# A change to a kernel

A Trainium2 kernel in Tile for eight cores. Each change is traced through the code before it is run; then its result is given, and at the end why.

## The inputs

From the reference program:

~~~python
kernel_name = 'mk_seq_preln_d1_jaxref_r8_8492e7'
~~~

The reference program's inputs, by name, type and shape, before any split over the cores:

~~~text
L0_attn_x: bfloat16 [2, 1024, 128]
L0_attn_h_filter: bfloat16 [4, 128]
L0_attn_g_filter: bfloat16 [4, 128]
L0_attn_h_synth: bfloat16 [4, 128]
L0_attn_g_synth: bfloat16 [4, 128]
L0_attn_norm_gamma: bfloat16 [128]
L0_attn_norm_beta: bfloat16 [128]
L0_ffn_gate_w: bfloat16 [16, 128]
L0_ffn_up_w: bfloat16 [16, 512, 128]
L0_ffn_up_b: bfloat16 [16, 512]
L0_ffn_gw: bfloat16 [16, 512, 128]
L0_ffn_gb: bfloat16 [16, 512]
L0_ffn_down_w: bfloat16 [16, 128, 512]
L0_ffn_down_b: bfloat16 [16, 128]
L0_ffn_sh_gate_w: bfloat16 [256, 128]
L0_ffn_sh_up_w: bfloat16 [256, 128]
L0_ffn_sh_down_w: bfloat16 [128, 256]
~~~

## The kernel

This version passes the check below. Parts that the changes do not touch are left out, as marked.

~~~python
import concourse.bass as bass
from concourse import mybir
F32 = mybir.dt.float32
F16 = mybir.dt.float16
BF16 = mybir.dt.bfloat16
I32 = mybir.dt.int32
ALU = mybir.AluOpType
ACT = mybir.ActivationFunctionType
G8 = [list(range(8))]
LN_EPS = 1e-5
ATT_EPS = 1e-6
CAP = 256
WARM = dict(wa=8, wb=0, wd=0, we=1, wf=2, wg=2, wi=6, wk=4, wl=1, ws0=1, ws1=5, ws2=4, wq=0, wp=1)
NPASS = 3
BIG = 4096
def input_shard_spec():
    e8 = ("core_a", "core_b", "hbm")
    return {
        "L0_attn_x": ("core_a", None, None),
        "L0_ffn_up_w": (e8, None, None),
        "L0_ffn_up_b": (e8, None),
        "L0_ffn_gw": (e8, None, None),
        "L0_ffn_gb": (e8, None),
        "L0_ffn_down_w": (e8, None, None),
        "L0_ffn_down_b": (e8, None),
    }
def kernel(tc, ins, outs):
    nc = tc.nc
    with tc.manual_schedule():
        _body(tc, nc, ins, outs[0])
def _body(tc, nc, ins, out):
    V, S, P, T = nc.vector, nc.scalar, nc.gpsimd, nc.tensor
    x = ins["L0_attn_x"]
    ds = bass.ds
# ... lines 35 to 38 left out
    ):
        def ct(shape, dt, name):
            return cp.tile(shape, dt, name=name)
        def wt(shape, dt, name):
            return wp.tile(shape, dt, name=name)
        def ps1(shape, name, dt=F32):
            return pp.tile(shape, dt, name=name, tag="one", bufs=4)
# ... lines 46 to 50 left out
        V.memset(dz[:], 0.0)
        def warm(key, full):
            n = full.shape[-1]
            for i in range(WARM.get(key, 0)):
                T.matmul(full, lhsT=dz[:, 0:128], rhs=dz[:, 0:n], start=True, stop=True)
# ... lines 56 to 88 left out
        nc.sync.dma_start(out=shd[:], in_=ins["L0_ffn_sh_down_w"][:, :])
        def iota(shape, pattern, name, dt=F32, base=0, cm=0):
            t_ = ct(shape, dt, name)
            P.iota(t_[:], pattern=pattern, base=base, channel_multiplier=cm, allow_small_or_imprecise_dtypes=True)
            return t_
        irow = iota([128, 128], [[1, 128]], "irow")
        pcol = iota([128, 1], [[0, 1]], "pcol", cm=1)
        pi = iota([128, 2], [[0, 2]], "pi", dt=I32, cm=1)
        i8 = iota([128, 16, 8], [[1, 16], [0, 8]], "i8")
        epst = ct([128, 3], F32, "epst")
        V.memset(epst[:, 0:1], LN_EPS)
        V.memset(epst[:, 1:2], 1e-12)
        V.memset(epst[:, 2:3], ATT_EPS / 256)
        idh = ct([128, 128], F16, "idh")
        idb = ct([128, 128], BF16, "idb")
        V.tensor_scalar(out=idb[:], in0=irow[:], scalar1=pcol[:], scalar2=None, op0=ALU.is_equal)
        V.tensor_scalar(out=idh[:], in0=irow[:], scalar1=pcol[:], scalar2=None, op0=ALU.is_equal)
        pi8 = ct([128, 4], I32, "pi8")
        for i, (a_, o_) in enumerate(((3, ALU.logical_shift_right), (63, ALU.bitwise_and), (31, ALU.bitwise_and), (5, ALU.logical_shift_right))):
            V.tensor_scalar(out=pi8[:, i:i + 1], in0=pi[:, 0:1], scalar1=a_, scalar2=None, op0=o_)
        pf8 = ct([128, 4], F32, "pf8")
        V.tensor_copy(pf8[:], pi8[:])
        brk = ct([128, 6], F32, "brk")
        cof = ct([128, 2, 6], F32, "cof")
        for i, (k_, c_, l_) in enumerate(((0, 4, 36), (4, -2, -2), (8, -1, -1), (24, 1, 1), (28, 2, 2), (-1, 0, -32))):
            V.memset(brk[:, i:i + 1], float(k_))
            V.memset(cof[:, 0, i:i + 1], c_ / 32)
            V.memset(cof[:, 1, i:i + 1], l_ / 32)
        bsum = wt([128, 3, 6], F32, "bsum")
        for i, o_ in enumerate((ALU.max, ALU.is_equal, ALU.is_lt)):
            V.scalar_tensor_tensor(out=bsum[:, i], in0=brk[:], scalar=pf8[:, 2:3], in1=cof[:, i // 2], op0=o_, op1=ALU.mult)
        tdd = ct([128, 3], F32, "tdd")
        V.tensor_reduce(out=tdd[:], in_=bsum[:], axis=mybir.AxisListType.X, op=ALU.add)
        V.tensor_scalar(out=tdd[:, 0:1], in0=tdd[:, 0:1], scalar1=-3.0, scalar2=None, op0=ALU.add)
        pid = nc.partition_id()
        q = pid % 4
        b4 = pid // 4
        e01 = ct([128, 2], F32, "e01")
        V.memset(e01[:, 0:1], 0.0)
        V.memset(e01[:, 1:2], 1.0)
        fac = ct([128, 4], F32, "fac")
        V.memset(fac[:], 1024.0 - CAP)
        V.memset(fac[:, 1:4:2], 2 * (1024.0 - CAP))
        tau2 = ct([128, 2], F32, "tau2")
        ktab = ct([128, 2], F32, "ktab")
        tabA = ct([128, 8], F32, "tabA")
        def search_tables():
            for i in range(2):
                V.scalar_tensor_tensor(out=tau2[:, i:i + 1], in0=pf8[:, 3:4], scalar=2.0, in1=tdd[:, 0:1], op0=(ALU.is_lt, ALU.is_ge)[i], op1=ALU.mult)
                V.tensor_scalar(out=ktab[:, i:i + 1], in0=pf8[:, 3:4], scalar1=-2.0 * i, scalar2=None, op0=ALU.add)
            es = wt([128, 2], F32, "es")
            V.tensor_scalar(out=es[:], in0=e01[:], scalar1=ktab[:, ds(pid % 2, 1)], scalar2=None, op0=ALU.is_equal)
            V.tensor_copy(tabA[:, 0:1], tdd[:, 2:3])
            V.tensor_copy(tabA[:, 1:2], tdd[:, 1:2])
            V.tensor_scalar(out=tabA[:, 2:3], in0=tdd[:, 1:2], scalar1=1.0 / 64, scalar2=None, op0=ALU.mult)
            V.scalar_tensor_tensor(out=tabA[:, 3:4], in0=tdd[:, 1:2], scalar=-1.0 / 64, in1=tdd[:, 2:3], op0=ALU.mult, op1=ALU.add)
            V.tensor_scalar(out=tabA[:, 4:6], in0=es[:], scalar1=tabA[:, 3:4], scalar2=None, op0=ALU.mult)
            V.tensor_scalar(out=tabA[:, 6:8], in0=es[:], scalar1=tabA[:, 2:3], scalar2=None, op0=ALU.mult)
        onesh = ct([128, 512], F16, "onesh")
        P.memset(onesh[:], 1.0)
        msk1 = ct([128, 520], F32, "msk1")
        P.memset(msk1[:], 1.0)
        P.memset(msk1[:, 0:3], 0.0)
        P.memset(msk1[:, 515:520], 0.0)
        msk2 = ct([1, 260], F16, "msk2")
        P.memset(msk2[:], 0.0)
        P.memset(msk2[:, 0:1], -30000.0)
# ... lines 156 to 166 left out
        P.memset(db[:], 0.0)
        nc.sync.dma_start(out=db[0:1, :], in_=ins["L0_ffn_down_b"][:, :].rearrange("e d -> (e d)").unsqueeze(0))
        hTa = ct([128, 8, 256], F16, "hTa")
        hNa = ct([128, 8, 256], F16, "hNa")
        eoa = [ct([128, 8, 128], F16, "eoa%d" % i) for i in range(4)]
        posd = nc.dram_tensor("posd", [8, 4, 128], F16, kind="Internal")
# ... lines 173 to 175 left out
        cntr = ct([128, 8, 1], F32, "cntr")
        xo = xt[:, ds(q, 1), :, :].rearrange("p a j c -> p (a j) c")
        xhq = xh[:, ds(q, 1), :].rearrange("p a c -> p (a c)")
        mkw = ct([128, 136], F32, "mkw")
        P.tensor_copy(mkw[:], msk1[:, ds(q * 128, 136)])
        mk2 = ct([128, 67], F32, "mk2")
        P.tensor_copy(mk2[:], msk3[:, ds(q * 64, 67)])
        st1 = wt([128, 3, 6], F32, "st1")
        for j in range(2):
# ... lines 185 to 189 left out
        V.bn_stats(out=st1[0:64, 2, :], in_=xhq)
        V.bn_aggr(out=mv1[0:64, 2, :], in_=st1[0:64, 2, :])
# ... lines 192 to 196 left out
        D = ct([128, 18, 128], F16, "D")
# ... lines 198 to 200 left out
        xnh = wt([64, 128], F16, "xnh")
        xps = ps1([128, 2, 128], "xps", F16)
        xhp = ps1([128, 64], "xhp", F16)
        for j in range(2):
            V.tensor_scalar(out=xn[:, j, :], in0=xo[:, j, :], scalar1=mv1[:, j, 0:1], scalar2=rs1[:, j:j + 1],
                            op0=ALU.subtract, op1=ALU.mult)
            T.transpose(xps[:, j, :], xn[:, j, :], idh[:])
        V.tensor_copy(fT[:, 0:8], fps[:])
        P.tensor_scalar(out=D[:, 3, :], in0=idh[:], scalar1=fT[:, 3:4], scalar2=None, op0=ALU.mult)
        V.tensor_scalar(out=xnh[:], in0=xhq, scalar1=mv1[0:64, 2, 0:1], scalar2=rs1[0:64, 2:3], op0=ALU.subtract, op1=ALU.mult)
        warm("wd", l1f[:])
        T.transpose(xhp[:], xnh[:], idh[0:64, 0:64])
        for i in range(3):
            V.tensor_scalar(out=D[:, i, :], in0=idh[:], scalar1=fT[:, i:i + 1], scalar2=None, op0=ALU.mult)
        xnT = ct([128, 276], F16, "xnT")
        S.copy(xnT[:, 8:264].rearrange("c (p j) -> c j p", j=2), xps[:])
        S.copy(xnT[:, 0:8], xhp[:, 0:8])
        S.copy(xnT[:, 264:275], xhp[:, 32:43])
        S.preload_act_table_set("natural_log_exp_and_others")
        DH = [D[:, k, :] for k in range(4)]
        DG = [D[:, 4 + k, :] for k in range(4)]
        DHS = [D[:, 8 + k, :] for k in range(5)]
        DGS = [D[:, 13 + k, :] for k in range(5)]
        fps2 = ps1([128, 8], "fpsb", BF16)
        T.transpose(fps2[:], fb[:], idb[0:8, 0:8])
        for k in range(4):
            T.matmul(l1p, lhsT=DH[k], rhs=xnT[:, ds(1 + k, 136, 2)], start=(k == 0), stop=(k == 3))
        V.tensor_copy(fT[:, 8:16], fps2[:])
        fS = ct([128, 2, 5], F32, "fS")
        f2 = fT[:, 8:16].rearrange("p (s k) -> p s k", s=2)
        V.tensor_tensor(out=fS[:, :, 3:5], in0=f2[:, :, 0:3:2], in1=f2[:, :, 1:4:2], op=ALU.add)
        V.tensor_tensor(out=fS[:, :, 1:2], in0=f2[:, :, 1:2], in1=f2[:, :, 2:3], op=ALU.add)
        V.tensor_copy(fS[:, :, 0:3:2], f2[:, :, 0:4:3])
        l1s = wt([128, 136], F16, "l1s")
        V.tensor_tensor(out=l1s[:], in0=l1p, in1=mkw[:], op=ALU.mult)
# ... lines 236 to 238 left out
        for k in range(4):
            T.matmul(ltN, lhsT=l1s[:, ds(2 + k, 64, 2)], rhs=DH[k], start=(k == 0), stop=(k == 3))
        for i in range(4, 8):
            V.tensor_scalar(out=D[:, i, :], in0=idh[:], scalar1=fT[:, i:i + 1], scalar2=None, op0=ALU.mult)
# ... lines 243 to 248 left out
        warm("wf", kvf[:])
        def mkD(i, eng):
            if eng is S:
                S.mul(D[:, 8 + i, :], idh[:], fS[:, i // 5, i % 5:i % 5 + 1])
            else:
                V.tensor_scalar(out=D[:, 8 + i, :], in0=idh[:], scalar1=fS[:, i // 5, i % 5:i % 5 + 1], scalar2=None, op0=ALU.mult)
# ... lines 255 to 261 left out
        V.scalar_tensor_tensor(out=qN[:], in0=exN[:], scalar=1.0, in1=reN[:], op0=ALU.min, op1=ALU.add)
        bmask = ct([128, 128], F32, "bmask")
        V.tensor_scalar(out=bmask[:], in0=i8[:].rearrange("p a b -> p (a b)"), scalar1=pf8[:, 0:1],
                        scalar2=1.0 / 256, op0=ALU.is_equal, op1=ALU.mult)
        T.matmul(kvp, lhsT=qN[:], rhs=vN[:, 0:129], start=True, stop=True)
        kvb = wt([128, 128], F32, "kvb")
        V.tensor_tensor(out=kvb[:], in0=kvp[:, 0:128], in1=bmask[:], op=ALU.mult)
        S.copy(kvc[:, 8:9], kvp[:, 128:129])
        V.tensor_reduce(out=kvc[:, 0:8], in_=kvb[:].rearrange("p (a b) -> p b a", b=8), axis=mybir.AxisListType.X, op=ALU.add)
        with (
            tc.collective(replica_groups=G8, shared_outs=[kva[:], cntr[:], hTa[:], hNa[:], eoa[0][:], eoa[1][:], eoa[2][:], eoa[3][:], posd, fall[:]], sems=12) as cc,
        ):
# ... lines 274 to 292 left out
            with tc.psum_pool(name="pw", bufs=1) as pw:
                gps = pw.tile([128, 32], BF16, name="gps", tag="w", bufs=2)
# ... lines 295 to 317 left out
                qT = wt([128, 67], F16, "qT")
                V.scalar_tensor_tensor(out=qT[:], in0=exT[:], scalar=1.0, in1=reT[:], op0=ALU.min, op1=ALU.add)
                for i in (8, 9, 5, 6):
                    mkD(i, S)
# ... lines 322 to 330 left out
                def wtrans(dst, srcs, name):
                    pt_ = pw.tile([128, 512], BF16, name=name, tag="w", bufs=2)
                    for i, s_ in enumerate(srcs):
                        T.transpose(pt_[:, 128 * i:128 * i + 128], s_, idb[:])
                    S.copy(dst, pt_[:, 0:128 * len(srcs)])
                S.activation(bnd[:], nps[:], ACT.Ln, scale=128 * 1.05, bias=epst[:, 1:2])
                S.activation(bnd[:], bnd[:], ACT.Exp, scale=0.5)
                gsb = ct([128, 18], F32, "gsb")
                V.tensor_copy(gsb[:, 2:18], gps[:, 16:32])
                wN = ct([128, 2], F16, "wN")
                V.tensor_copy(wN[:], gps[:, ds(pid * 2, 2)])
                wB4 = ct([128, 4, 4, 32], F16, "wB4")
                P.tensor_copy(wB4[:].rearrange("p b e k -> p (b e) k"), w16[:].unsqueeze(2).broadcast_to([128, 16, 32]))
                wB = ct([128, 128], F16, "wB")
                P.tensor_copy(wB[:].rearrange("p (e k) -> p e k", e=2), wN[:].unsqueeze(2).broadcast_to([128, 2, 64]))
                imh = ct([128, 2, 64], F32, "imh")
                P.iota(imh[:], pattern=[[1, 2], [0, 64]], base=0, channel_multiplier=0, allow_small_or_imprecise_dtypes=True)
                jrow = ct([128, 2, 64], F32, "jrow")
                P.iota(jrow[:], pattern=[[0, 2], [1, 64]], base=0, channel_multiplier=0, allow_small_or_imprecise_dtypes=True)
                cc.wait_inc(s_kv, 16, acquire=[kva[:]])
                kvs = wt([128, 9], F32, "kvs")
                V.tensor_reduce(out=kvs[:], in_=kva[:, ds(b4 * 4, 4), 0:9].rearrange("p r f -> p f r"), axis=mybir.AxisListType.X, op=ALU.add)
                zm = wt([128, 128], F16, "zm")
                V.tensor_scalar(out=zm[:], in0=bmask[:], scalar1=kvs[:, 8:9], scalar2=None, op0=ALU.mult)
                kvm = wt([128, 128], F16, "kvm")
                V.scalar_tensor_tensor(out=kvm[:].rearrange("p (a b) -> p a b", b=8), in0=bmask[:].rearrange("p (a b) -> p a b", b=8), scalar=256.0,
                                       in1=kvs[:, 0:8].unsqueeze(1).broadcast_to([128, 16, 8]), op0=ALU.mult, op1=ALU.mult)
                lo = [pw.tile([128, 128], F32, name="lo%d" % i, tag="lo%d" % i, bufs=1) for i in range(2)]
                taps1 = (((3, 0), (4, 1)), ((0, 0), (1, 1), (2, 2)))
                for par in range(2):
                    for i, (c, o) in enumerate(taps1[par]):
                        T.matmul(lw[par], lhsT=DGS[c], rhs=h2s[:, o:o + 65], start=(i == 0), stop=False)
                den = ps1([128, 67], "den")
                num = ps1([128, 67], "num")
                T.matmul(den[:], lhsT=zm[:], rhs=qT[:], start=True, stop=True)
                T.matmul(num[:], lhsT=kvm[:], rhs=qT[:], start=True, stop=True)
                for i in (3, 4, 0, 1, 2):
                    mkD(i, V)
                taps0 = (((0, 0), (1, 1), (2, 2)), ((3, 1), (4, 2)))
                for par in range(2):
                    T.matmul(lo[par][:], lhsT=xnT[:, ds(8 + par, 128, 2)], rhs=idh[:], start=True, stop=False)
                    for c, o in taps0[par]:
                        T.matmul(lo[par][:], lhsT=h1s[:, o:o + 128], rhs=DGS[c], start=False, stop=False)
                rd = wt([128, 67], F32, "rd")
                S.activation(rd[:], den[:], ACT.Ln, bias=epst[:, 2:3])
                S.activation(rd[:], rd[:], ACT.Exp, scale=-1.0)
                at = wt([128, 67], F16, "at")
                S.preload_act_table_set("abs_reciprocal_sqrt_and_small")
                wtrans(shT[:], [shg[:, 0, :], shg[:, 1, :], shu[:, 0, :], shu[:, 1, :]], "shp")
                V.tensor_tensor(out=at[:], in0=num[:], in1=rd[:], op=ALU.mult)
                thr4 = wt([128, 4], F32, "thr4")
                bd2 = bnd[:].rearrange("p (b h) -> p h b", h=2)
                search_tables()
                V.tensor_scalar(out=thr4[:], in0=bd2[:, 0], scalar1=tau2[:, 0:1], scalar2=None, op0=ALU.mult)
                V.scalar_tensor_tensor(out=thr4[:], in0=bd2[:, 1], scalar=tau2[:, 1:2], in1=thr4[:], op0=ALU.mult, op1=ALU.add)
                own = wt([128, 2], F32, "own")
                V.tensor_copy(own[:, 0:1], bnd[:, ds(pid, 1)])
                V.tensor_copy(own[:, 1:2], fac[:, ds(pid // 2, 1)])
                wtrans(shdT[:], [shd[:, 0:128], shd[:, 128:256]], "shdp")
                W0 = lambda: wtrans(gwT[:, 0, :], [gw[:, 0, t, :] for t in range(4)], "gwp0")
                W1 = lambda: wtrans(uwT[:, 0, :], [uw[:, 0, t, :] for t in range(4)], "uwp0")
                l1w = wt([128, 130], F16, "l1w")
                for par in range(2):
                    n_ = len(taps1[par])
                    for i, (c, o) in enumerate(taps1[par]):
                        T.matmul(lw[par], lhsT=DHS[c], rhs=at[:, o:o + 65], start=False, stop=(i == n_ - 1))
                    V.tensor_tensor(out=l1w[:].rearrange("c (i s) -> c s i", s=2)[:, par, :], in0=lw[par],
                                    in1=mkw[:, 2:132].rearrange("c (i s) -> c s i", s=2)[:, par, :], op=ALU.mult)
                for par in range(2):
                    n_ = len(taps0[par])
                    for i, (c, o) in enumerate(taps0[par]):
                        T.matmul(lo[par][:], lhsT=l1w[:, o:o + 128], rhs=DHS[c], start=False, stop=(i == n_ - 1))
                st2 = wt([128, 2, 6], F32, "st2")
                mv2 = wt([128, 2, 2], F32, "mv2")
# ... lines 405 to 431 left out
                for j in range(2):
                    V.tensor_scalar(out=h16[:, 128 * j:128 * j + 128], in0=x1[:, j, :], scalar1=mv3[:, j, 0:1], scalar2=rs3[:, j:j + 1],
                                    op0=ALU.subtract, op1=ALU.mult)
                    T.transpose(hps[j][:], h16[:, 128 * j:128 * j + 128], idh[:])
                S.copy(hT[:, 0:128], hps[0][:])
                V.tensor_copy(hT[:, 128:256], hps[1][:])
                cc.remote_dma_broadcast_einops(hTa[:], hT[:], remote_sem=s_hT, repeat="R p f -> S p R f")
            with tc.psum_pool(name="pl", bufs=1, reuse_waits="tile") as pl:
                def ps2(shape, name, dt=F32):
                    return pl.tile(shape, dt, name=name, tag="two", bufs=2)
# ... lines 442 to 446 left out
                for b in range(4):
                    T.matmul(lgL[b % 2][:, 256 * (b // 2):256 * (b // 2) + 256], lhsT=wB4[:, b].rearrange("p e k -> p (e k)"), rhs=hT[:], start=True, stop=True)
                for b in range(0, 4, 2):
                    c0 = 128 * b
                    V.tensor_scalar(out=jkD[:, c0:c0 + 256], in0=lgL[0][:, c0:c0 + 256], scalar1=thr4[:, b:b + 1], scalar2=-128.0, op0=ALU.is_lt, op1=ALU.add,
                                    accum_out=cn4[:, b:b + 1])
                    S.activation(jkA[:, c0:c0 + 256], lgL[1][:, c0:c0 + 256], ACT.Sign, scale=-1.0, bias=thr4[:, b + 1:b + 2], accum_out=cn4[:, b + 1:b + 2])
                V.tensor_copy(cn8[:].rearrange("p (b h) f -> p b (h f)", h=2), cn4[:].unsqueeze(2).broadcast_to([128, 4, 2]))
                cc.remote_dma_broadcast_einops(cntr[:], cn8[:], remote_sem=s_ct, rearrange="R p S f -> S p R f")
                S.preload_act_table_set("silu_and_others")
                cc.remote_dma_broadcast_einops(hNa[:], h16[:], remote_sem=s_hN, repeat="R p f -> S p R f")
                warm("wk", lgf[:])
                m1 = ct([128, 128], F16, "m1")
                V.tensor_scalar(out=m1[:], in0=imh[:].rearrange("p a b -> p (a b)"), scalar1=ktab[:, ds(pid % 2, 1)], scalar2=None, op0=ALU.is_equal)
                m2 = ct([128, 128], F16, "m2")
                V.scalar_tensor_tensor(out=m2[:], in0=jrow[:].rearrange("p a b -> p (a b)"), scalar=1.0 / 64, in1=m1[:], op0=ALU.mult, op1=ALU.mult)
                bhalf = ct([128, 128], F16, "bhalf")
                V.tensor_copy(bhalf[:].rearrange("p (e k) -> p e k", e=2), hm[:, :, 0:64])
                umat = ct([128, 128], F16, "umat")
                uimat = ct([128, 128], F16, "uimat")
                V.tensor_scalar(out=umat[:], in0=irow[:], scalar1=pcol[:], scalar2=None, op0=ALU.is_gt)
                V.tensor_scalar(out=uimat[:], in0=irow[:], scalar1=pcol[:], scalar2=None, op0=ALU.is_ge)
                ones_n = ct([128, 128], F16, "ones_n")
                P.memset(ones_n[:], -1.0)
                cbig = ct([128, 64], F16, "cbig")
                P.memset(cbig[:], BIG / 128)
                ibig = ct([128, 128], F16, "ibig")
                P.tensor_scalar(out=ibig[:], in0=idh[:], scalar1=-float(BIG), scalar2=None, op0=ALU.mult)
                ubig = ct([128, 128], F16, "ubig")
                P.tensor_tensor(out=ubig[:], in0=umat[:], in1=ibig[:], op=ALU.add)
                umat_n = ct([128, 128], F16, "umat_n")
                uimat_n = ct([128, 128], F16, "uimat_n")
                ubig_n = ct([128, 128], F16, "ubig_n")
                for dst_, src_ in ((umat_n, umat), (uimat_n, uimat), (ubig_n, ubig)):
                    P.tensor_scalar(out=dst_[:], in0=src_[:], scalar1=-1.0, scalar2=None, op0=ALU.mult)
                slot = ct([128, 2], F32, "slot")
                V.tensor_scalar(out=slot[:, 0:1], in0=pcol[:], scalar1=0.0, scalar2=None, op0=ALU.add)
                V.tensor_scalar(out=slot[:, 1:2], in0=pcol[:], scalar1=128.0, scalar2=None, op0=ALU.add)
                P.tensor_copy(itab4[:], itab[:].unsqueeze(2).broadcast_to([128, 256, 4]))
                cc.wait_inc(s_hT, 16, acquire=[hTa[:]])
                lgB = [ps2([128, 1024], "lgB%d" % i) for i in range(2)]
                for c in range(4):
                    T.matmul(lgB[c // 2][:, 512 * (c % 2):512 * (c % 2) + 512], lhsT=wB[:],
                             rhs=hTa[:, 2 * c:2 * c + 2, :].rearrange("p a b -> p (a b)"), start=True, stop=True)
                lgn = lgf[:, 0:32].rearrange("p (a b) -> p a b", b=2)
                lgs = wt([128, 2, 2, 8], F32, "lgs")
                lgc = wt([128, 2, 2, 2, 8], F32, "lgc")
                lgd = wt([128, 2, 2, 2, 8], F32, "lgd")
                thr = wt([128, NPASS], F32, "thr")
                cnt = wt([128, 2, NPASS], F32, "cnt")
                flg = wt([128, NPASS], F16, "flg")
                fl8 = wt([128, 8], F16, "fl8")
                csum = wt([128, 1], F32, "csum")
                sb = wt([128, 6], F32, "sb")
                cfl = wt([128, 2], F32, "cfl")
                ns = wt([128, 2, 2], F32, "ns")
                mk = wt([128, 2, 2, 2, 8], F16, "mk")
                nne = [None] * NPASS
                def wsp(i):
                    pt_ = ps1([128, 512], "wsp%d" % i, BF16)
                    for t in range(4):
                        T.transpose(pt_[:, 128 * t:128 * t + 128], uw[:, 1, t, :] if i == 0 else dw[:, i - 1, 128 * t:128 * t + 128], idb[:])
                    return pt_, (uwT[:, 1, :], dwT[:, 0, :], dwT[:, 1, :])[i]
                def count(i):
                    V.tensor_scalar(out=jkD[:], in0=lgB[0][:], scalar1=thr[:, i:i + 1], scalar2=CAP - 512.0 - 1024.0, op0=ALU.is_lt, op1=ALU.add,
                                    accum_out=cnt[:, 0, i:i + 1])
                    S.activation(jkA[:], lgB[1][:], ACT.Sign, scale=-1.0, bias=thr[:, i:i + 1], accum_out=cnt[:, 1, i:i + 1])
                def flags(i):
                    V.scalar_tensor_tensor(out=flg[:, i:i + 1], in0=cnt[:, 1, i:i + 1], scalar=-0.5, in1=cnt[:, 0, i:i + 1],
                                           op0=ALU.mult, op1=ALU.is_ge)
                    nn = None
                    if i + 1 < NPASS:
                        nnf = ps1([128, 512], "nn%d" % i)
                        nn = nnf[:, 0:1]
                        warm("ws%d" % i, nnf[:])
                        T.matmul(nn, lhsT=bhalf[:], rhs=flg[:, i:i + 1], start=True, stop=True)
                    nnef = ps1([128, 512], "nne%d" % i)
                    nne[i] = nnef[:, 0:2]
                    if i + 1 == NPASS:
                        warm("ws%d" % i, nnef[:])
                    for e in range(2):
                        T.matmul(nne[i][:, e:e + 1], lhsT=hm[:, e, :], rhs=flg[:, i:i + 1], start=True, stop=True)
                    return nn
                cc.wait_inc(s_ct, 16, acquire=[cntr[:]])
                V.tensor_reduce(out=csum[:], in_=cntr[:].rearrange("p r f -> p f r"), axis=mybir.AxisListType.X, op=ALU.add)
                V.scalar_tensor_tensor(out=fl8[:], in0=csum[:].broadcast_to([128, 8]), scalar=own[:, 1:2], in1=tabA[:], op0=ALU.is_le, op1=ALU.mult)
                nf = [ps1([128, 512], "nf%d" % i) for i in range(2)]
                warm("ws0", nf[0][:])
                T.matmul(nf[0][:, 0:1], lhsT=m1[:], rhs=fl8[:, 0:1], start=True, stop=False)
                T.matmul(nf[0][:, 0:1], lhsT=m2[:], rhs=fl8[:, 1:2], start=False, stop=True)
                T.matmul(nf[1][:, 0:1], lhsT=m1[:], rhs=fl8[:, 3:4], start=True, stop=False)
                T.matmul(nf[1][:, 0:1], lhsT=m2[:], rhs=fl8[:, 2:3], start=False, stop=True)
                T.matmul(nf[1][:, 1:2], lhsT=m1[:], rhs=fl8[:, 2:3], start=True, stop=True)
                T.matmul(nf[1][:, 2:6], lhsT=onesh[:, 0:128], rhs=fl8[:, 4:8], start=True, stop=True)
                V.tensor_scalar(out=thr[:, 1:2], in0=nf[0][:, 0:1], scalar1=own[:, 0:1], scalar2=None, op0=ALU.mult)
                count(1)
                for r in range(8):
                    for par in range(2):
                        T.matmul(lgn[:, 2 * r + par, :], lhsT=hTa[:, r, 128 * par:128 * par + 128], rhs=wN[:], start=True, stop=True)
                w0 = wsp(0)
                S.mul(sb[:], nf[1][:, 0:6], own[:, 0:1])
                S.copy(w0[1], w0[0][:])
                nn = flags(1)
                V.tensor_copy(lgs[:].rearrange("p a e r -> p r a e"), lgn.rearrange("p (r a) e -> p r a e", a=2))
                V.scalar_tensor_tensor(out=cfl[:], in0=sb[:, 4:6], scalar=-1.0 / 64, in1=sb[:, 2:4], op0=ALU.mult, op1=ALU.add)
                V.scalar_tensor_tensor(out=thr[:, 2:3], in0=nn, scalar=sb[:, 1:2], in1=sb[:, 0:1], op0=ALU.mult, op1=ALU.add)
                for i in range(2):
                    P.tensor_tensor(out=lgc[:, :, i], in0=lgs[:], in1=(sb[:, 2:4], cfl[:])[i].unsqueeze(1).unsqueeze(3).broadcast_to([128, 2, 2, 8]), op=ALU.subtract)
                count(2)
                for i in (1, 2):
                    wi = wsp(i)
                    S.copy(wi[1], wi[0][:])
                flags(2)
                def less(out_, in0, i, op):
                    V.tensor_tensor(out=out_[:].rearrange("p a h e r -> p (a h) e r"), in0=in0[:].rearrange("p a h e r -> p (a h) e r"),
                                    in1=ns[:, i].unsqueeze(1).unsqueeze(3).broadcast_to([128, 4, 2, 8]), op=op)
                V.tensor_tensor(out=ns[:, 0], in0=nne[1], in1=sb[:, 4:6], op=ALU.mult)
                less(lgd, lgc, 0, ALU.subtract)
                V.scalar_tensor_tensor(out=ns[:, 1], in0=nne[2], scalar=1.0 / 64, in1=sb[:, 4:6], op0=ALU.mult, op1=ALU.mult)
                less(mk, lgd, 1, ALU.is_ge)
                mkf = mk[:].rearrange("p a h e r -> p a (h e) r")
                V.tensor_tensor(out=zx[:, :, 1:9], in0=mk[:, 0].rearrange("p h e r -> p (h e) r"), in1=mk[:, 1].rearrange("p h e r -> p (h e) r"), op=ALU.add)
                xs = wt([128, 4, 9], F16, "xs")
                V.tensor_tensor_scan(out=xs[:].rearrange("p e k -> p (e k)"), data0=rmask[:].rearrange("p e k -> p (e k)"),
                                     data1=zx[:].rearrange("p e k -> p (e k)"), initial=0.0, op0=ALU.mult, op1=ALU.add)
                sgu = [ps1([128, 512], "sgu%d" % i) for i in range(2)]
                for i in range(2):
                    for t in range(2):
                        T.matmul(sgu[i][:, 256 * t:256 * t + 256], lhsT=shT[:, 256 * i + 128 * t:256 * i + 128 * t + 128], rhs=hT[:], start=True, stop=True)
                ssl = wt([128, 512], F16, "ssl")
                S.activation(ssl[:], sgu[0][:], ACT.Silu)
# ... lines 578 to 583 left out
                tie = [pps[:, 2:4, par, :] for par in range(2)]
                T.matmul(ppf[:, 0:64], lhsT=onesh[:, 0:128], rhs=cbig[:], start=True, stop=False)
                for par in range(2):
                    T.matmul(both[par], lhsT=ubig[:], rhs=mkf[:, par], start=False, stop=False)
                    T.matmul(both[par], lhsT=(umat, uimat)[par][:], rhs=mkf[:, 1 - par], start=False, stop=False)
                    T.matmul(tie[par], lhsT=ubig_n[:], rhs=mkf[:, par, 0:2], start=False, stop=False)
                    T.matmul(tie[par], lhsT=(umat_n, uimat_n)[par][:], rhs=mkf[:, 1 - par, 0:2], start=False, stop=False)
                for par in range(2):
                    T.matmul(tie[par], lhsT=ones_n[:], rhs=xs[:, 0:2, 0:8], start=False, stop=False)
                    T.matmul(tie[par], lhsT=onesh[:, 0:128], rhs=xs[:, 0:2, 8:9].broadcast_to([128, 2, 8]), start=False, stop=False)
                    T.matmul(both[par], lhsT=onesh[:, 0:128], rhs=xs[:, :, 0:8], start=False, stop=(par == 1))
                xgf = [ps1([128, 512], "xg0")]
# ... lines 596 to 605 left out
                cols = [[None] * 16, [None] * 16]
                def pool_cols(e, j0, n):
                    for j in range(j0, j0 + n):
                        pm1 = ct([128, 256], F16, "pm%d_%d" % (e, j))
                        P.tensor_scalar(out=pm1[:], in0=itab[:], scalar1=posf[:, e, j - 14:j - 13], scalar2=None, op0=ALU.is_equal)
                        cols[e][j] = pm1[:]
# ... lines 612 to 625 left out
            with tc.psum_pool(name="pg", bufs=1, reuse_waits="tile") as pg:
                cc.wait_inc(s_hN, 16, acquire=[hNa[:]])
                def onehots(e, j0, n):
                    pm = ct([128, 256, n], F16, "pm%d_%d" % (e, j0))
                    V.tensor_tensor(out=pm[:], in0=(itab2 if n == 2 else itab4)[:], in1=pose[:, e, j0:j0 + n].unsqueeze(1).broadcast_to([128, 256, n]), op=ALU.is_equal)
                    for j in range(n):
                        cols[e][j0 + j] = pm[:, :, j]
# ... lines 633 to 639 left out
                P.tensor_tensor(out=sac[:], in0=ssu[:], in1=ssl[:], op=ALU.mult)
                def gather(e, xg, js, last=15):
                    for j in js:
                        par, r = j // 8, j % 8
                        T.matmul(xg, lhsT=hNa[:, r, 128 * par:128 * par + 128], rhs=cols[e][j], start=(j == 0), stop=(j == last))
# ... lines 645 to 648 left out
                gu = [[], []]
                def score(e):
                    lsp = ps1([128, 2], "lsp%d" % e)
                    for h in range(2):
                        T.matmul(lsp[:, h:h + 1], lhsT=xin[e][:, 128 * h:128 * h + 128], rhs=wN[:, e:e + 1], start=True, stop=True)
                    S.activation(sc[e][:], lsp[:], ACT.Tanh, scale=0.5)
                    V.tensor_scalar(out=sc[e][:], in0=sc[e][:], scalar1=0.5, scalar2=0.5, op0=ALU.mult, op1=ALU.add)
                def gate_up(e):
                    for t2 in range(2):
                        for wT in (gwT, uwT):
                            g_ = pg.tile([128, 512], F32, name="gu%d%d" % (e, len(gu[e])), tag="g", bufs=4)
                            for i in range(2):
                                t = 2 * t2 + i
                                T.matmul(g_[:, 256 * i:256 * i + 256], lhsT=wT[:, e, 128 * t:128 * t + 128], rhs=xin[e][:], start=True, stop=True)
                            gu[e].append(g_)
                def act(e):
                    for t in range(4):
                        sl = wt([128, 256], F16, "sl%d%d" % (e, t))
                        c = slice(256 * (t % 2), 256 * (t % 2) + 256)
                        S.activation(sl[:], gu[e][2 * (t // 2)][:, c], ACT.Silu, bias=gsb[:, 2 + 4 * e + t:3 + 4 * e + t])
                        ac = wt([128, 256], F16, "ac%d%d" % (e, t))
                        V.scalar_tensor_tensor(out=ac[:], in0=gu[e][2 * (t // 2) + 1][:, c], scalar=gsb[:, 10 + 4 * e + t:11 + 4 * e + t],
                                               in1=sl[:], op0=ALU.add, op1=ALU.mult)
                        acts[e].append(ac)
                def down(e, mid=None):
                    ep = [ps1([128, 128], "ep%d%d" % (e, h)) for h in range(2)]
                    for h in range(2):
# ... lines 676 to 685 left out
                pt = ct([128, 2, 2, 8, 2, 128], F16, "pt")
                def tokrows(e, h):
                    V.tensor_scalar(out=pt[:, h, e].rearrange("p a b c -> p (a b c)"), in0=posB[:, e].rearrange("p a b c -> p (a b c)"),
                                    scalar1=slot[:, h:h + 1], scalar2=None, op0=ALU.is_equal)
# ... lines 690 to 705 left out
                fo = [wt([128, 128], BF16, "fo%d" % i) for i in range(2)]
                def combine(i, par, rs=range(8)):
                    e, h = i // 2, i % 2
                    for R in rs:
                        T.matmul(fin[par][:], lhsT=pt[:, h, e, R, par, :], rhs=eoa[i][:, R, :], start=False, stop=(i == 3 and R == 7))
                def arrived(i):
                    cc.wait_inc(s_eo[i], 16, acquire=[eoa[i][:]])
                for par in range(2):
# ... lines 714 to 743 left out
~~~

## The check

Each version is built for the chip and then run in the instruction-level simulator with its race detector on. The run must end, and the outputs must be finite and agree with the reference within bounds. A version can fail by a data race, a semaphore race, a deadlock, NaN or inf, wrong values, a read of memory that it has not written, or a refusal by the build. The simulator fills memory that was never written with NaN and refuses most reads of bytes that still belong to an earlier tile. Tile gives a tile its slot at its first write; tiles of one tag take their slots in the order in which the code first writes them, while other ready work may be reordered; a deadlock over slots is found when the kernel is built.

## Change 1, to the kernel above

~~~diff
--- before.py
+++ after.py
@@ -99,6 +99,9 @@
         V.memset(epst[:, 0:1], LN_EPS)
         V.memset(epst[:, 1:2], 1e-12)
         V.memset(epst[:, 2:3], ATT_EPS / 256)
+        pid = nc.partition_id()
+        q = pid % 4
+        b4 = pid // 4
         idh = ct([128, 128], F16, "idh")
         idb = ct([128, 128], BF16, "idb")
         V.tensor_scalar(out=idb[:], in0=irow[:], scalar1=pcol[:], scalar2=None, op0=ALU.is_equal)
@@ -108,42 +111,9 @@
             V.tensor_scalar(out=pi8[:, i:i + 1], in0=pi[:, 0:1], scalar1=a_, scalar2=None, op0=o_)
         pf8 = ct([128, 4], F32, "pf8")
         V.tensor_copy(pf8[:], pi8[:])
-        brk = ct([128, 6], F32, "brk")
-        cof = ct([128, 2, 6], F32, "cof")
-        for i, (k_, c_, l_) in enumerate(((0, 4, 36), (4, -2, -2), (8, -1, -1), (24, 1, 1), (28, 2, 2), (-1, 0, -32))):
-            V.memset(brk[:, i:i + 1], float(k_))
-            V.memset(cof[:, 0, i:i + 1], c_ / 32)
-            V.memset(cof[:, 1, i:i + 1], l_ / 32)
-        bsum = wt([128, 3, 6], F32, "bsum")
-        for i, o_ in enumerate((ALU.max, ALU.is_equal, ALU.is_lt)):
-            V.scalar_tensor_tensor(out=bsum[:, i], in0=brk[:], scalar=pf8[:, 2:3], in1=cof[:, i // 2], op0=o_, op1=ALU.mult)
-        tdd = ct([128, 3], F32, "tdd")
-        V.tensor_reduce(out=tdd[:], in_=bsum[:], axis=mybir.AxisListType.X, op=ALU.add)
-        V.tensor_scalar(out=tdd[:, 0:1], in0=tdd[:, 0:1], scalar1=-3.0, scalar2=None, op0=ALU.add)
-        pid = nc.partition_id()
-        q = pid % 4
-        b4 = pid // 4
-        e01 = ct([128, 2], F32, "e01")
-        V.memset(e01[:, 0:1], 0.0)
-        V.memset(e01[:, 1:2], 1.0)
         fac = ct([128, 4], F32, "fac")
         V.memset(fac[:], 1024.0 - CAP)
         V.memset(fac[:, 1:4:2], 2 * (1024.0 - CAP))
-        tau2 = ct([128, 2], F32, "tau2")
-        ktab = ct([128, 2], F32, "ktab")
-        tabA = ct([128, 8], F32, "tabA")
-        def search_tables():
-            for i in range(2):
-                V.scalar_tensor_tensor(out=tau2[:, i:i + 1], in0=pf8[:, 3:4], scalar=2.0, in1=tdd[:, 0:1], op0=(ALU.is_lt, ALU.is_ge)[i], op1=ALU.mult)
-                V.tensor_scalar(out=ktab[:, i:i + 1], in0=pf8[:, 3:4], scalar1=-2.0 * i, scalar2=None, op0=ALU.add)
-            es = wt([128, 2], F32, "es")
-            V.tensor_scalar(out=es[:], in0=e01[:], scalar1=ktab[:, ds(pid % 2, 1)], scalar2=None, op0=ALU.is_equal)
-            V.tensor_copy(tabA[:, 0:1], tdd[:, 2:3])
-            V.tensor_copy(tabA[:, 1:2], tdd[:, 1:2])
-            V.tensor_scalar(out=tabA[:, 2:3], in0=tdd[:, 1:2], scalar1=1.0 / 64, scalar2=None, op0=ALU.mult)
-            V.scalar_tensor_tensor(out=tabA[:, 3:4], in0=tdd[:, 1:2], scalar=-1.0 / 64, in1=tdd[:, 2:3], op0=ALU.mult, op1=ALU.add)
-            V.tensor_scalar(out=tabA[:, 4:6], in0=es[:], scalar1=tabA[:, 3:4], scalar2=None, op0=ALU.mult)
-            V.tensor_scalar(out=tabA[:, 6:8], in0=es[:], scalar1=tabA[:, 2:3], scalar2=None, op0=ALU.mult)
         onesh = ct([128, 512], F16, "onesh")
         P.memset(onesh[:], 1.0)
         msk1 = ct([128, 520], F32, "msk1")
@@ -207,6 +177,25 @@
             T.transpose(xps[:, j, :], xn[:, j, :], idh[:])
         V.tensor_copy(fT[:, 0:8], fps[:])
         P.tensor_scalar(out=D[:, 3, :], in0=idh[:], scalar1=fT[:, 3:4], scalar2=None, op0=ALU.mult)
+        def col(name, n=1):
+            return ct([128, n], F32, name)
+        def pts(out_, in_, a_, op0, b_=None, op1=None):
+            kw = {} if op1 is None else {"op1": op1}
+            P.tensor_scalar(out=out_, in0=in_, scalar1=a_, scalar2=b_, op0=op0, **kw)
+        def ptt(out_, a_, b_, op):
+            P.tensor_tensor(out=out_, in0=a_, in1=b_, op=op)
+        kk = pf8[:, 2:3]
+        i3 = iota([128, 3], [[1, 3]], "i3", base=-1)
+        k3, c3, tau3, dd, z3, lt2, tau2, ktab, es, tabA = [col(n_, w_) for n_, w_ in (
+            ("k3", 3), ("c3", 3), ("tau3", 3), ("dd", 3), ("z3", 3), ("lt2", 1), ("tau2", 2), ("ktab", 2), ("es", 2), ("tabA", 8))]
+        pts(k3[:], i3[:], kk, ALU.add)
+        pts(c3[:], k3[:], 8.0, ALU.max, 24.0, ALU.min)
+        pts(c3[:], c3[:], -1.0 / 16, ALU.mult, -0.5, ALU.add)
+        pts(tau3[:], k3[:], 3.0 / 32, ALU.mult)
+        ptt(tau3[:], tau3[:], c3[:], ALU.add)
+        pts(lt2[:], pf8[:, 3:4], 2.0, ALU.is_lt)
+        ptt(tau2[:, 0:1], lt2[:], tau3[:, 1:2], ALU.mult)
+        ptt(tau2[:, 1:2], tau3[:, 1:2], tau2[:, 0:1], ALU.subtract)
         V.tensor_scalar(out=xnh[:], in0=xhq, scalar1=mv1[0:64, 2, 0:1], scalar2=rs1[0:64, 2:3], op0=ALU.subtract, op1=ALU.mult)
         warm("wd", l1f[:])
         T.transpose(xhp[:], xnh[:], idh[0:64, 0:64])
@@ -343,10 +332,22 @@
                 P.tensor_copy(wB4[:].rearrange("p b e k -> p (b e) k"), w16[:].unsqueeze(2).broadcast_to([128, 16, 32]))
                 wB = ct([128, 128], F16, "wB")
                 P.tensor_copy(wB[:].rearrange("p (e k) -> p e k", e=2), wN[:].unsqueeze(2).broadcast_to([128, 2, 64]))
-                imh = ct([128, 2, 64], F32, "imh")
-                P.iota(imh[:], pattern=[[1, 2], [0, 64]], base=0, channel_multiplier=0, allow_small_or_imprecise_dtypes=True)
-                jrow = ct([128, 2, 64], F32, "jrow")
-                P.iota(jrow[:], pattern=[[0, 2], [1, 64]], base=0, channel_multiplier=0, allow_small_or_imprecise_dtypes=True)
+                imh = iota([128, 2, 64], [[1, 2], [0, 64]], "imh")
+                jrow = iota([128, 2, 64], [[0, 2], [1, 64]], "jrow")
+                e01 = iota([128, 2], [[1, 2]], "e01")
+                ptt(dd[:, 0:2], tau3[:, 1:3], tau3[:, 0:2], ALU.subtract)
+                ptt(dd[:, 2:3], dd[:, 1:2], dd[:, 0:1], ALU.subtract)
+                pts(z3[:, 0:1], kk, 0.0, ALU.is_equal)
+                pts(z3[:, 1:2], z3[:, 0:1], -35.0 / 32, ALU.mult)
+                pts(z3[:, 2:3], z3[:, 0:1], 3.0 / 32, ALU.mult)
+                ptt(tabA[:, 0:1], dd[:, 0:1], z3[:, 1:2], ALU.add)
+                ptt(tabA[:, 1:2], dd[:, 2:3], z3[:, 2:3], ALU.add)
+                pts(tabA[:, 2:3], tabA[:, 1:2], 1.0 / 64, ALU.mult)
+                for i in range(2):
+                    pts(ktab[:, i:i + 1], pf8[:, 3:4], -2.0 * i, ALU.add)
+                pts(es[:], e01[:], ktab[:, ds(pid % 2, 1)], ALU.is_equal)
+                pts(tabA[:, 4:6], es[:], tabA[:, 0:1], ALU.mult)
+                pts(tabA[:, 6:8], es[:], tabA[:, 2:3], ALU.mult)
                 cc.wait_inc(s_kv, 16, acquire=[kva[:]])
                 kvs = wt([128, 9], F32, "kvs")
                 V.tensor_reduce(out=kvs[:], in_=kva[:, ds(b4 * 4, 4), 0:9].rearrange("p r f -> p f r"), axis=mybir.AxisListType.X, op=ALU.add)
@@ -380,7 +381,6 @@
                 V.tensor_tensor(out=at[:], in0=num[:], in1=rd[:], op=ALU.mult)
                 thr4 = wt([128, 4], F32, "thr4")
                 bd2 = bnd[:].rearrange("p (b h) -> p h b", h=2)
-                search_tables()
                 V.tensor_scalar(out=thr4[:], in0=bd2[:, 0], scalar1=tau2[:, 0:1], scalar2=None, op0=ALU.mult)
                 V.scalar_tensor_tensor(out=thr4[:], in0=bd2[:, 1], scalar=tau2[:, 1:2], in1=thr4[:], op0=ALU.mult, op1=ALU.add)
                 own = wt([128, 2], F32, "own")
@@ -460,29 +460,14 @@
                 V.tensor_scalar(out=m1[:], in0=imh[:].rearrange("p a b -> p (a b)"), scalar1=ktab[:, ds(pid % 2, 1)], scalar2=None, op0=ALU.is_equal)
                 m2 = ct([128, 128], F16, "m2")
                 V.scalar_tensor_tensor(out=m2[:], in0=jrow[:].rearrange("p a b -> p (a b)"), scalar=1.0 / 64, in1=m1[:], op0=ALU.mult, op1=ALU.mult)
-                bhalf = ct([128, 128], F16, "bhalf")
-                V.tensor_copy(bhalf[:].rearrange("p (e k) -> p e k", e=2), hm[:, :, 0:64])
-                umat = ct([128, 128], F16, "umat")
-                uimat = ct([128, 128], F16, "uimat")
-                V.tensor_scalar(out=umat[:], in0=irow[:], scalar1=pcol[:], scalar2=None, op0=ALU.is_gt)
-                V.tensor_scalar(out=uimat[:], in0=irow[:], scalar1=pcol[:], scalar2=None, op0=ALU.is_ge)
+                m3 = ct([128, 128], F16, "m3")
+                V.tensor_tensor(out=m3[:], in0=m2[:], in1=m1[:], op=ALU.subtract)
                 ones_n = ct([128, 128], F16, "ones_n")
                 P.memset(ones_n[:], -1.0)
                 cbig = ct([128, 64], F16, "cbig")
                 P.memset(cbig[:], BIG / 128)
                 ibig = ct([128, 128], F16, "ibig")
                 P.tensor_scalar(out=ibig[:], in0=idh[:], scalar1=-float(BIG), scalar2=None, op0=ALU.mult)
-                ubig = ct([128, 128], F16, "ubig")
-                P.tensor_tensor(out=ubig[:], in0=umat[:], in1=ibig[:], op=ALU.add)
-                umat_n = ct([128, 128], F16, "umat_n")
-                uimat_n = ct([128, 128], F16, "uimat_n")
-                ubig_n = ct([128, 128], F16, "ubig_n")
-                for dst_, src_ in ((umat_n, umat), (uimat_n, uimat), (ubig_n, ubig)):
-                    P.tensor_scalar(out=dst_[:], in0=src_[:], scalar1=-1.0, scalar2=None, op0=ALU.mult)
-                slot = ct([128, 2], F32, "slot")
-                V.tensor_scalar(out=slot[:, 0:1], in0=pcol[:], scalar1=0.0, scalar2=None, op0=ALU.add)
-                V.tensor_scalar(out=slot[:, 1:2], in0=pcol[:], scalar1=128.0, scalar2=None, op0=ALU.add)
-                P.tensor_copy(itab4[:], itab[:].unsqueeze(2).broadcast_to([128, 256, 4]))
                 cc.wait_inc(s_hT, 16, acquire=[hTa[:]])
                 lgB = [ps2([128, 1024], "lgB%d" % i) for i in range(2)]
                 for c in range(4):
@@ -534,10 +519,27 @@
                 warm("ws0", nf[0][:])
                 T.matmul(nf[0][:, 0:1], lhsT=m1[:], rhs=fl8[:, 0:1], start=True, stop=False)
                 T.matmul(nf[0][:, 0:1], lhsT=m2[:], rhs=fl8[:, 1:2], start=False, stop=True)
-                T.matmul(nf[1][:, 0:1], lhsT=m1[:], rhs=fl8[:, 3:4], start=True, stop=False)
-                T.matmul(nf[1][:, 0:1], lhsT=m2[:], rhs=fl8[:, 2:3], start=False, stop=True)
+                T.matmul(nf[1][:, 0:1], lhsT=m1[:], rhs=fl8[:, 0:1], start=True, stop=False)
+                T.matmul(nf[1][:, 0:1], lhsT=m3[:], rhs=fl8[:, 2:3], start=False, stop=True)
                 T.matmul(nf[1][:, 1:2], lhsT=m1[:], rhs=fl8[:, 2:3], start=True, stop=True)
                 T.matmul(nf[1][:, 2:6], lhsT=onesh[:, 0:128], rhs=fl8[:, 4:8], start=True, stop=True)
+                bhalf = ct([128, 128], F16, "bhalf")
+                V.tensor_copy(bhalf[:].rearrange("p (e k) -> p e k", e=2), hm[:, :, 0:64])
+                umat = ct([128, 128], F16, "umat")
+                uimat = ct([128, 128], F16, "uimat")
+                V.tensor_scalar(out=umat[:], in0=irow[:], scalar1=pcol[:], scalar2=None, op0=ALU.is_gt)
+                V.tensor_scalar(out=uimat[:], in0=irow[:], scalar1=pcol[:], scalar2=None, op0=ALU.is_ge)
+                ubig = ct([128, 128], F16, "ubig")
+                P.tensor_tensor(out=ubig[:], in0=umat[:], in1=ibig[:], op=ALU.add)
+                umat_n = ct([128, 128], F16, "umat_n")
+                uimat_n = ct([128, 128], F16, "uimat_n")
+                ubig_n = ct([128, 128], F16, "ubig_n")
+                for dst_, src_ in ((umat_n, umat), (uimat_n, uimat), (ubig_n, ubig)):
+                    P.tensor_scalar(out=dst_[:], in0=src_[:], scalar1=-1.0, scalar2=None, op0=ALU.mult)
+                slot = ct([128, 2], F32, "slot")
+                P.tensor_scalar(out=slot[:, 0:1], in0=pcol[:], scalar1=0.0, scalar2=None, op0=ALU.add)
+                P.tensor_scalar(out=slot[:, 1:2], in0=pcol[:], scalar1=128.0, scalar2=None, op0=ALU.add)
+                P.tensor_copy(itab4[:], itab[:].unsqueeze(2).broadcast_to([128, 256, 4]))
                 V.tensor_scalar(out=thr[:, 1:2], in0=nf[0][:, 0:1], scalar1=own[:, 0:1], scalar2=None, op0=ALU.mult)
                 count(1)
                 for r in range(8):
@@ -560,7 +562,7 @@
                 def less(out_, in0, i, op):
                     V.tensor_tensor(out=out_[:].rearrange("p a h e r -> p (a h) e r"), in0=in0[:].rearrange("p a h e r -> p (a h) e r"),
                                     in1=ns[:, i].unsqueeze(1).unsqueeze(3).broadcast_to([128, 4, 2, 8]), op=op)
-                V.tensor_tensor(out=ns[:, 0], in0=nne[1], in1=sb[:, 4:6], op=ALU.mult)
+                V.scalar_tensor_tensor(out=ns[:, 0], in0=nne[1], scalar=-1.0, in1=sb[:, 4:6], op0=ALU.add, op1=ALU.mult)
                 less(lgd, lgc, 0, ALU.subtract)
                 V.scalar_tensor_tensor(out=ns[:, 1], in0=nne[2], scalar=1.0 / 64, in1=sb[:, 4:6], op0=ALU.mult, op1=ALU.mult)
                 less(mk, lgd, 1, ALU.is_ge)
~~~

### Trace

1. The diff, in order.
 - H1/H2: `pid`, `q`, `b4` move up. `brk`, `cof`, `bsum`, `tdd`, `search_tables` and the memset `e01` go. `fac` stays.
 - H3: GpSimd helpers `pts` and `ptt`, `i3`, ten small `[128,n]` tiles, then `k3`, `c3`, `tau3`, `lt2`, `tau2`.
 - H4: `imh`, `jrow`, `e01` through `iota`; `dd`, `z3`, `tabA`, `ktab`, `es` on GpSimd before the `s_kv` wait.
 - H5: the `search_tables()` call goes.
 - H6: `m3` added; `bhalf`, `umat`, `uimat`, `ubig`, negatives, `slot`, `itab4` leave this place.
 - H7: `nf[1][:, 0:1]` uses `fl8` columns 0 and 2 with `m1` and `m3`; the moved block lands after the `nf` matmuls, `slot` now on GpSimd.
 - H8: `ns[:, 0]` becomes `(nne[1] - 1) * sb[:, 4:6]`.
 No semaphore, PSUM tag or bank assignment is altered.

2. H1/H2. Is any removed name still read? The printed uses of `tdd`, `brk`, `cof`, `bsum` all lie in removed lines. `fac[:, ds(pid // 2, 1)]` still has its two memsets. `q` is first printed in `xo = xt[:, ds(q, 1)...`, after the new definition. `idb`, `idh`, `pi8` and `pf8` are not moved.

3. H3: what grid did the old table hold? With k = partition & 31, old tau = (4k - 2max(4,k) - max(8,k) + max(24,k) + 2max(28,k))/32 - 3. At k=0: 64/32 - 3 = -1. At k=8: 88/32 - 3 = -0.25. At k=16: 0. At k=31: 124/32 - 3 = 0.875. Slopes are 4, 2, 1, 2, 4 in 32nds.
 New tau = 3k/32 - clip(k,8,24)/16 - 0.5. At k=0: -1. At k=8: 0.75 - 1 = -0.25. At k=16: 1.5 - 1.5 = 0. At k=31: 2.90625 - 2 = 0.90625. Slopes are 3, 1, 3.
 The grid differs at k=4 (-0.625 against -0.5). Is that a wrong value? It is a search grid, so it matters only if the difference tables disagree with it; step 5 tests them.

4. H3 operands and order. `i3` has base -1, so `k3` is k-1, k, k+1, and `tau3[:, 1:2]` is tau(k). `tau2` column 0 is tau where `pf8[:, 3]` < 2 and column 1 is tau minus that, the same pair as the old is_lt/is_ge. `thr4` on VectorE reads it later. The first reader of every tile has an earlier writer: `k3` before `c3`, both before `tau3`, `lt2` before `tau2`. All GpSimd operands are SBUF, so its lack of a PSUM path is untouched.
 Could back-to-back GpSimd instructions read stale bytes? The Trainium skill's page GPSIMD Engine Reference warns that consecutive Pool instructions do not order different cores, where one reads partitions another core wrote. Every access here starts at partition 0 with 128 partitions, so core k reads only its own 16; the kernel also leaves its dependencies to Tile rather than to hand-written semaphores.

5. H4 tables. `dd[:, 0]` = tau(k) - tau(k-1). At k=0 that is 3/32, and `z3[:, 1]` adds -35/32, giving -1 = tau(0). `dd[:, 2]` is the second difference: 0 at k=0 plus 3/32 from `z3[:, 2]`; -2/32 at k=8; +2/32 at k=24; 0 elsewhere.
 Prefix sums through j give tau(j) from column 0 and tau(j+1) - tau(j) from column 1. For j=10: 3/32 - 2/32 = 1/32, the slope there. For j=31: 1/32 + 2/32 = 3/32. The tables agree with the new grid. All values are short binary fractions; 3/2048, 1/1024 and -1 are exact in the F16 `fl8`.

6. H4 lookups. `z3[:, 0:1]` is written before columns 1 and 2 read it, and `dd[:, 0:2]` before `dd[:, 2:3]`. `ktab` precedes `es`, whose scalar is `ktab[:, ds(pid % 2, 1)]`. Is a register offset usable on GpSimd? `P.tensor_copy(mkw[:], msk1[:, ds(q * 128, 136)])` already takes one there, though as a stream rather than a scalar; the Trainium skill does not say that a scalar operand differs. `e01` by iota is 0, 1, as the memsets gave. `max`, `min` and `is_lt` are ALU operations; `is_equal` and `mult` already run in `P.tensor_scalar`. No printed line is illegal on this account, but these forms are new on GpSimd.

7. H5: with the call gone, does `thr4` read `tau2` late enough? `tau2` is written in H3, long before. `tabA` is read at `fl8`, and `ktab` at `m1`; both writers are in H4, earlier in the program. `tabA[:, 3:4]` is now the one column written by nobody. Who reads it? `fl8` takes `in1=tabA[:]`, all eight columns, with `op1=ALU.mult`. Column 3 of `tabA` is therefore read with no write. Step 4's ordering list did not cover this column.

8. Following that finding. The writes to `tabA` in the new code are `0:1`, `1:2`, `2:3`, `4:6`, `6:8`. No `memset` of `tabA` is printed, and it is created inside the changed hunk by `col`. The left-out stretches after H3 are unchanged by the diff, and the old kernel wrote column 3 only in `search_tables`, so the unchanged text had no reason to fill it.
 The statement reading it is unchanged: `V.scalar_tensor_tensor(out=fl8[:], in0=csum[:].broadcast_to([128, 8]), scalar=own[:, 1:2], in1=tabA[:], op0=ALU.is_le, op1=ALU.mult)`. On all 128 partitions it reads bytes 12 to 15 of the 32-byte row. Memory never written is NaN in the simulator, and a 0/1 flag times NaN is NaN, so `fl8[:, 3]` would be NaN if the read went through.

9. Does column 3 travel on? The `nf` matmuls read `fl8` columns 0, 1, 2 and 4:8; column 3 is no longer used. So the output itself would be unaffected; the fault is the read of unwritten memory at `fl8`. If the bytes belonged to an earlier tile the access would be refused too. Either fault would come from the same instruction.

10. H6/H7 arithmetic. m3 = j/64 - 1 on the mask, so `nf[1]` column 0 is tau + (j/64 - 1)w/64, equal to the old (tau - w/64) + (w/64)(j/64). Moved tiles: outside the moved block, `bhalf` is first read in `flags(1)`, `umat`/`ubig` in the `both`/`tie` matmuls, `slot` in `tokrows`, `itab4` in `onehots`, all after the new place. `ibig` still precedes `ubig`.

11. H8. `sb[:, 2:4]` is now tau instead of tau - w/64, and nne - 1 restores it: tau + (nne-1)w/64 both ways. `lgc` for i=1 shifts by the same amount. One PSUM input, `nne[1]`, is legal for VectorE.

12. Weighing. The rewritten arithmetic, orders and moved blocks close. One fault stands on every schedule: `tabA[:, 3:4]` lost its only writer while `fl8` still reads all eight columns. The forecast is a stop at that read for memory never written, ahead of any numerical comparison; a report as NaN on the way is the second possibility.

Verdict before the run: it reads memory that it has not written, or goes out of bounds (chance of passing: 6 in 100).

### Result

The version read memory that it had not written, or went out of bounds.

~~~text
concourse.bass_interp.WorkerFailure: Worker process crashed during simulation: 3 (exit code 1), 4 (exit code 1), 5 (exit code 1), 6 (exit code 1), 7 (exit code 1), 8 (exit code 1)
Worker 3 raised RuntimeError: Attempt to read data for sbuf tensor tabA_255 (id: 66) accessed memory that's partially uninitialized
(The other workers' errors are in this exception's `raised`, and on stderr.)
~~~

## Trying a fix

Step 8 already found it: worker 3's `tabA_255` is `tabA`, "partially uninitialized" because `tabA[:, 3:4]` lost its writer. One write of that column before `fl8` suffices; no matmul uses `fl8[:, 3:4]`, so zero serves. No other printed read shows the slip.

~~~diff
--- before.py
+++ after.py
@@ -344,4 +344,5 @@
                 ptt(tabA[:, 1:2], dd[:, 2:3], z3[:, 2:3], ALU.add)
                 pts(tabA[:, 2:3], tabA[:, 1:2], 1.0 / 64, ALU.mult)
+                P.memset(tabA[:, 3:4], 0.0)
                 for i in range(2):
                     pts(ktab[:, i:i + 1], pf8[:, 3:4], -2.0 * i, ALU.add)
~~~

All eight columns of `tabA` are now written before `fl8` reads them, and column 3 becomes zero, which no `nf` matmul takes. The patch adds no tile, semaphore or PSUM use. The first fault may have hidden a numerical one in the new search grid or in `ns[:, 0]`, since the run stopped before comparing outputs. The recounted grid, `m3` product and shifted base agree, so a pass is likely. Chance of passing: 88 in 100.

The patched version passed the check.

The run confirms that one write of `tabA[:, 3:4]` closes the refused read and that the new tables, `m3` and the shifted base agree with the reference within the check's bounds; the patched version was not run on a chip. The patch gives up no part of the change, but it only quiets the check: the column it fills feeds nothing but `fl8[:, 3]`, which no printed matmul takes, so by the code it changes no output. Splitting the `fl8` statement into columns `0:3` and `4:8` would also serve.

## Why change 1 failed

The deciding rule, from the check's text and borne out by the message, is that a VectorE read of SBUF memory that the version has not written fails, whether or not a later instruction uses the value. Before the change, `search_tables` wrote `tabA[:, 3:4]` ahead of the whole-tile read at `fl8`.

By the code, a chip would give the same outputs: the stale column reaches only `fl8[:, 3]`, which no printed matmul of the failing version reads. Only the checker objects.

The trace in hindsight. Step 7 decided it; step 8 listed the writes, and step 9 rightly kept the stale column out of the outputs.

One step claims too much. Step 4, checking the third hunk, says "The first reader of every tile has an earlier writer"; for `tabA` column 3 there is none, and step 7 corrects it.

The recounts of steps 3 and 5 hold: the new grid gives -1, -0.25, 0 and 0.90625 at k = 0, 8, 16 and 31, and the second differences are -2/32 at 8 and +2/32 at 24.

The patched version keeps the GpSimd scalar at a register offset, the `max`/`min` forms and the new grid, so the simulator's check accepts them. Step 8's remark on left-out stretches was inference; the message bears it out.

To carry over. When a table's builder is rewritten and one column loses its writer, list the column ranges written against every whole-tile read such as `in1=tabA[:]`, even if nothing downstream uses the missing column.
